# A change to a kernel

A Trainium2 kernel in raw Bass. Each change is traced through the code before it is run; then its result is given, and at the end why.

## The inputs

From the reference program:

~~~python
kernel_name = 'mk_gnn_resnorm_d1_gnn_r64_321fbf'
_drawn_inputs = setup_inputs
def setup_inputs(seed: int=0):
    np.random.seed(seed)
    _w = jnp.asarray
    def _rec_inputs():
        import jax
        import jax.numpy as jnp
        _gk = jax.random.key(seed)
        x = -0.000202 + 1 * jax.random.normal(jax.random.fold_in(_gk, 1), (100000, 256), jnp.float32)
        src = jax.random.randint(jax.random.fold_in(_gk, 2), (25000,), 0, 100000, jnp.int32)
        dst = jnp.minimum((100000 * jax.random.uniform(jax.random.fold_in(_gk, 3), (25000,)) ** 2.0).astype(jnp.int32), 99999)
        _o = jnp.argsort(dst, stable=True)
        src = src[_o]
        dst = dst[_o]
        return (x, src, dst)
    x, src, dst = _rec_inputs()
    def _L0_gnn_setup():
        import jax, jax.numpy as jnp
        import numpy as np
        N_NODES = 25000
        N_EDGES = 6250
        D = 256
        key = jax.random.key(seed)
        k1, k2, k3, k4, k5 = jax.random.split(key, 5)
        feat = jax.random.normal(k1, (N_NODES, D), dtype=jnp.float32)
        src = jax.random.randint(k2, (N_EDGES,), 0, N_NODES, dtype=jnp.int32)
        dst = jax.random.randint(k3, (N_EDGES,), 0, N_NODES, dtype=jnp.int32)
        a = float(np.sqrt(6.0 / (D + D)))
        W1 = jax.random.uniform(k4, (D, D), minval=-a, maxval=a, dtype=jnp.float32)
        W2 = jax.random.uniform(k5, (D, D), minval=-a, maxval=a, dtype=jnp.float32)
        b = jnp.zeros((D,), dtype=jnp.float32)
        return {'feat': feat, 'W1': W1, 'W2': W2, 'b': b, 'src': src, 'dst': dst}
    _L0_gnn_all = _L0_gnn_setup()
    _L0_gnn_in = {k: v for k, v in _L0_gnn_all.items() if k in ('W1', 'W2', 'b')}
    del _L0_gnn_all
    return {'x': x, 'src': src, 'dst': dst, 'L0_gnn_W1': _L0_gnn_in['W1'], 'L0_gnn_W2': _L0_gnn_in['W2'], 'L0_gnn_b': _L0_gnn_in['b']}
def setup_inputs(seed=0):
    import zlib
    import numpy as np
    out = dict(_drawn_inputs(seed))
    spreads = {'L0_gnn_b': (0.0, 0.1)}
    factors = {}
    for name, (base, spread) in spreads.items():
        noise = np.random.default_rng([zlib.crc32(name.encode()), seed]).standard_normal(out[name].shape)
        drawn = base * np.exp(spread * noise) if base else spread * noise
        out[name] = jnp.asarray(drawn.astype(out[name].dtype))
    for name, factor in factors.items():
        out[name] = (out[name] * factor).astype(out[name].dtype)
    return out
~~~

## The kernel

This version passes the check below.

~~~python
def gnn_resnorm(nc, x, src, dst, w1, w2, b, out):
    from contextlib import ExitStack
    import concourse.bass as bass
    from concourse import mybir
    F32, F16, BF16, I32 = mybir.dt.float32, mybir.dt.float16, mybir.dt.bfloat16, mybir.dt.int32
    ALU = mybir.AluOpType
    ACT = mybir.ActivationFunctionType
    P = 128
    N, D = x.shape
    E = src.shape[0]
    KB = D // P
    TE = P - 1
    USED = -(-E // TE)
    PAIRS = -(-USED // 2)
    TILES = 2 * PAIRS
    TOP = P
    REST = TILES - TOP
    E_LAST = E - (USED - 1) * TE
    LO = 2 * P
    HI = -(-N // LO)
    TABLE = LO * HI
    PAD_SRC = TABLE - 1
    PAD_DST = N + N // 2
    SKIP = 1 << 18
    ONE = N % LO * HI + N // LO
    LN_EPS = 1e-5
    SLOPE = 0.01
    assert PAD_SRC >= N and USED == TILES - 1
    R = 8
    ROWS = P * R
    CHUNKS = N // ROWS
    LEFT = N - CHUNKS * ROWS
    RL = 7
    PL = LEFT // RL
    STEPS = CHUNKS + 1
    NX = 7
    AHEAD = 3
    assert PL * RL == LEFT and PL <= P
    HT = 5
    BATCHES = -(-USED // HT)
    HB = 3
    PER_STEP = 8
    HC = HI + 1
    HI_DVE = 1
    LS = -(-BATCHES // PER_STEP)
    LT = 6
    LOOKS = TILES // LT
    NL = 11
    assert LOOKS * LT == TILES and LOOKS % NL == 0
    NF = 12
    XP, DP = 20, 34
    KX, KD = 2 * XP, 2 * DP
    EARLY = 12
    XLEAD, DLEAD = 28, DP - 2
    NM, NA, NZ, NS, NK = 3, 2, 2, 4, 3
    LAST = 9
    def batch(k):
        return range(HT * k, min(HT * (k + 1), USED))
    FIRST_PAIR, EVERY = LS + 27, 5
    order = []
    for c in range(STEPS + 2):
        order.append(("dense", c))
        if c >= FIRST_PAIR and (c - FIRST_PAIR) % EVERY == 0 and (c - FIRST_PAIR) // EVERY < EARLY:
            order.append(("pair", (c - FIRST_PAIR) // EVERY))
    pairs_in = sum(1 for kind, _ in order if kind == "pair")
    order += [("pair", q) for q in range(pairs_in, PAIRS + LAST + 1)]
    x_chunks = x[0:CHUNKS * ROWS, :].rearrange("(c p r) d -> c p (r d)", p=P, r=R)
    o_chunks = out[0:CHUNKS * ROWS, :].rearrange("(c p r) d -> c p (r d)", p=P, r=R)
    x_left = x[CHUNKS * ROWS:N, :].rearrange("(p r) d -> p (r d)", r=RL)
    o_left = out[CHUNKS * ROWS:N, :].rearrange("(p r) d -> p (r d)", r=RL)
    table = nc.dram_tensor("degree_root_table", (TABLE, 1), F32).ap()
    keys = nc.dram_tensor("edge_keys", (TILES * P,), F32).ap()
    ctx = ExitStack()
    with ctx:
        def sb(name, shape, dt=F32, stack=ctx):
            return stack.enter_context(nc.sbuf_tensor(name, shape, dt))
        def pb(name, shape, dt=F32):
            return ctx.enter_context(nc.psum_tensor(name, shape, dt))
        def sem(name):
            return ctx.enter_context(nc.semaphore(name))
        def sems(name, n):
            return [sem(f"{name}{k}") for k in range(n)]
        ident = sb("ident", [P, P])
        w_sb = sb("w_sb", [P, 2, KB, D])
        eps = sb("eps", [P, 1])
        ones3 = sb("ones3", [3, P], BF16)
        bias3 = sb("bias3", [3, 2, D], BF16)
        cols = sb("cols", [P, 3, TILES])
        tix = sb("tix", [P, TILES, 2], I32)
        first_ix = sb("first_ix", [P, NF], I32)
        rix = sb("rix", [P, TILES, 2], I32)
        six = sb("six", [P, TILES, 1], I32)
        look = sb("look", [P, TILES, 2])
        weight = sb("weight", [P, TILES])
        lk_p = sb("lk_p", [P, 2, LT])
        xy = sb("xy", [P, NX, R, D])
        bst = sb("bst", [P, 2, R, 6])
        mv = sb("mv", [P, NX, R, 2])
        std = sb("std", [P, NX, R])
        rstd = sb("rstd", [P, NX, R])
        nmr = sb("nmr", [P, NX, R])
        xd = sb("xd", [P, KD, D])
        ss = sb("ss", [P, NS, 2])
        nrm = sb("nrm", [P, NS, 2])
        nrc = sb("nrc", [P, NS, 2])
        unit = sb("unit", [P, NS, 2])
        est = sb("est", [P, NS, 2, 6])
        emv = sb("emv", [P, NS, 2, 2])
        esd = sb("esd", [P, NS, 2])
        ers = sb("ers", [P, NS, 2])
        enm = sb("enm", [P, NS, 2])
        with ExitStack() as shared:
            iota_i = sb("iota_i", [P, LO + HC], I32, stack=shared)
            bb = sb("bb", [P, D], stack=shared)
            csq = sb("csq", [P, D], stack=shared)
            cst = sb("cst", [P, D], stack=shared)
            cn = sb("cn", [P, 4], stack=shared)
            split_f = sb("split_f", [1, 2, D], stack=shared)
            split_h = sb("split_h", [1, 3, D], BF16, stack=shared)
            rows_i = sb("rows_i", [P, 3, 2, P], I32, stack=shared)
            rows_f = sb("rows_f", [P, 3, 2, P], stack=shared)
            rows_k = sb("rows_k", [P, 2, P], stack=shared)
            cols_i = sb("cols_i", [P, 2, TILES], I32, stack=shared)
            hilo_i = sb("hilo_i", [P, 2, 2, TILES], I32, stack=shared)
            same = sb("same", [P, TILES], stack=shared)
        xs = sb("xs", [P, KX, D])
        with ExitStack() as early:
            iota_h = sb("iota_h", [P, LO + HC], F16, stack=early)
            step_at = sb("step_at", [P, TILES], stack=early)
            hilo = sb("hilo", [P, 2, 2, TILES], stack=early)
            with ExitStack() as shared:
                oh_lo = sb("oh_lo", [P, HB, HT, LO], F16, stack=shared)
                oh_hi = sb("oh_hi", [P, HB, HT, HC], F16, stack=shared)
            with ExitStack() as shared:
                root = sb("root", [P, 2, HI], stack=shared)
                below = sb("below", [P, 2, HI], stack=shared)
        kr = sb("kr", [P, NK, 2, P])
        match = sb("match", [P, NM, 2, P])
        ab = sb("ab", [P, NA, 2, 2, KB, P])
        xdt = sb("xdt", [P, 2, 2, KB, P])
        z = sb("z", [P, NZ, 2, D])
        sq = sb("sq", [P, D])
        ps = [pb(f"ps{k}", [P, 512]) for k in range(8)]
        hist = ps[4:6]
        ps_s, ps_x, ps_c = ps[0:2], ps[2], ps[6][0:1, 0:D]
        ps_cst = ps[7][:, 0:D].rearrange("p (o d) -> p o d", o=1)
        ring = [k % 3 for k in range(pairs_in - 3)]
        ring += [3] + ring[-2:] + ring[-3:-2]
        while len(ring) < PAIRS:
            ring.append(ring[-4])
        ps_e = [(ps[3], ps[4], ps[5], ps[7])[k] for k in ring]
        first_on_cst = ring.index(3)
        s_zero = sem("s_zero")
        s_look_one = sem("s_look_one")
        s_ident = sem("s_ident")
        s_iota = sem("s_iota")
        s_rows = sem("s_rows")
        s_bias = sem("s_bias")
        s_w = sem("s_w")
        s_setup = sem("s_setup")
        s_leakyb = sem("s_leakyb")
        s_rows_f = sem("s_rows_f")
        s_keys = sem("s_keys")
        s_cols = sem("s_cols")
        s_csq = sem("s_csq")
        s_split = sem("s_split")
        s_bias3 = sem("s_bias3")
        s_first = sem("s_first")
        s_rix = sem("s_rix")
        s_lows = sem("s_lows")
        s_step_at = sem("s_step_at")
        s_highs = sem("s_highs")
        s_hist = sem("s_hist")
        s_clip = sem("s_clip")
        s_root = sem("s_root")
        s_table = sem("s_table")
        s_load = sems("s_load", NX)
        s_store = sems("s_store", NX)
        s_added = sem("s_added")
        s_bst = sem("s_bst")
        s_var = sem("s_var")
        s_std = sem("s_std")
        s_recip = sem("s_recip")
        s_rstd = sem("s_rstd")
        s_normed = sem("s_normed")
        s_look = sems("s_look", NL)
        s_lkp = sem("s_lkp")
        s_weight = sem("s_weight")
        s_xsin = sems("s_xsin", 8)
        s_xdin = sems("s_xdin", 8)
        s_kr = sems("s_kr", NK)
        s_match = sem("s_match")
        s_csum = sem("s_csum")
        s_carry = sem("s_carry")
        s_turned = sem("s_turned")
        s_xdt = sem("s_xdt")
        s_sums = sem("s_sums")
        s_ab = sem("s_ab")
        s_emb = sem("s_emb")
        s_z = sem("s_z")
        s_leaky = sem("s_leaky")
        s_sq = sem("s_sq")
        s_norm = sem("s_norm")
        s_clamp = sem("s_clamp")
        s_unit = sem("s_unit")
        s_y = sem("s_y")
        s_est = sem("s_est")
        s_evar = sem("s_evar")
        s_esd = sem("s_esd")
        s_ers = sem("s_ers")
        s_enm = sem("s_enm")
        s_done = sem("s_done")
        s_scat = sems("s_scat", 4)
        block = ctx.enter_context(nc.Block())
        def parts(c):
            return (PL, RL) if c == CHUNKS else (P, R)
        def is_chunk(c):
            return 0 <= c < STEPS
        def is_pair(q):
            return 0 <= q < PAIRS
        def sources_in(t):
            return s_xsin[t % 8], 16 * (min(t, USED - 1 - (USED - 1 - t) % 8) // 8 + 1)
        def dests_in(t):
            t = 8 if t == 0 else t
            return s_xdin[t % 8], 16 * (min(t, USED - 1 - (USED - 1 - t) % 8) // 8 + 1)
        @block.sync
        def _(sp):
            def load(c):
                slot = c % NX
                pc, rc = parts(c)
                if c >= NX:
                    sp.wait_ge(s_store[slot], 16 * (c // NX))
                sp.dma_start(xy[0:pc, slot, 0:rc, :].rearrange("p r d -> p (r d)"),
                             x_left if pc == PL else x_chunks[c]).then_inc(s_load[slot], 16)
            def load_keys(q):
                if q >= NK:
                    sp.wait_ge(s_match, q - NK + 1)
                sp.dma_start(kr[:, q % NK, :, :].rearrange("p t e -> p (t e)"),
                             keys[bass.ds(q * 2 * P, 2 * P)].rearrange("(o e) -> o e", o=1).to_broadcast([P, 2 * P])
                             ).then_inc(s_kr[q % NK], 16)
            with nc.allow_non_contiguous_dma(reason="a few columns of indices"):
                sp.dma_start(first_ix[:, :], bass.AP(tensor=dst.tensor, offset=TE - 1, ap=[[1, P], [TE, NF]])
                             ).then_inc(s_first, 16)
            sp.dma_start(bb[:, :], b.rearrange("(o d) -> o d", o=1).to_broadcast([P, D])).then_inc(s_bias, 16)
            sp.wait_ge(s_zero, 1)
            for k, (vec, on) in enumerate(((src, 0), (dst, 0), (dst, 1))):
                def shifted_rows(first, tiles, width):
                    return bass.AP(tensor=vec.tensor, offset=first * TE - 1 + on, ap=[[TE, tiles], [1, width]])
                sp.dma_start(rows_i[0:1, k, 0, 1 - on:P],
                             vec[0:P - 1 + on].rearrange("(o e) -> o e", o=1)).then_inc(s_rows, 16)
                sp.dma_start(rows_i[1:P, k, 0, :], shifted_rows(1, TOP - 1, P)).then_inc(s_rows, 16)
                sp.dma_start(rows_i[0:REST - 2, k, 1, :], shifted_rows(TOP, REST - 2, P)).then_inc(s_rows, 16)
                sp.dma_start(rows_i[REST - 2:REST - 1, k, 1, 0:E_LAST + 1 - on],
                             shifted_rows(USED - 1, 1, E_LAST + 1 - on)).then_inc(s_rows, 16)
            for c in range(AHEAD):
                load(c)
            sp.wait_ge(s_split, 1)
            for k in range(3):
                for h in range(2):
                    sp.dma_start(bias3[k:k + 1, h, :], split_h[0:1, k, :]).then_inc(s_bias3, 16)
            sp.wait_ge(s_rows_f, 2)
            sp.dma_start(keys[0:TOP * P].rearrange("(t e) -> t e", e=P), rows_k[:, 0, :]).then_inc(s_keys, 16)
            sp.dma_start(keys[TOP * P:TILES * P].rearrange("(t e) -> t e", e=P), rows_k[0:REST, 1, :]).then_inc(s_keys, 16)
            def dense_step(c):
                if is_chunk(c + AHEAD):
                    load(c + AHEAD)
            def pair_step(q):
                if is_pair(q + NK):
                    load_keys(q + NK)
            for kind, n in order:
                if kind == "dense":
                    if n == 6:
                        sp.dma_start(w_sb[:, 0, :, :], w1.rearrange("(k p) n -> p k n", p=P)).then_inc(s_w, 16)
                        sp.dma_start(w_sb[:, 1, :, :], w2.rearrange("(k p) n -> p k n", p=P)).then_inc(s_w, 16)
                        sp.wait_ge(s_keys, 32)
                    if n == LS + 2:
                        sp.wait_ge(s_table, 32)
                        sp.wait_ge(s_hist, BATCHES)
                        for q in range(NK):
                            load_keys(q)
                    dense_step(n)
                else:
                    pair_step(n)
            for slot in range(NX):
                sp.wait_ge(s_store[slot], 16 * (-(-(STEPS - slot) // NX)))
        @block.gpsimd
        def _(pool):
            nc.gpsimd.memset(rows_i[:, 0, :, :], PAD_SRC)
            nc.gpsimd.memset(rows_i[:, 1, :, :], PAD_DST)
            nc.gpsimd.memset(rows_i[:, 2, :, :], PAD_DST + 1)
            nc.gpsimd.memset(ones3[:, :], 1.0)
            nc.gpsimd.memset(eps[:, :], LN_EPS)
            nc.gpsimd.memset(ident[:, :], 0.0).then_inc(s_zero, 1)
            pool.wait_ge(s_zero, 1)
            nc.gpsimd.affine_select(out=ident[:, :], in_=ident[:, :], compare_op=ALU.not_equal, fill=1.0,
                                    base=0, pattern=[[-1, P]], channel_multiplier=1).then_inc(s_ident, 1)
            nc.gpsimd.iota(iota_i[:, 0:LO], pattern=[[1, LO]], base=0, channel_multiplier=0)
            nc.gpsimd.iota(iota_i[:, LO:LO + HC], pattern=[[1, HC]], base=-1, channel_multiplier=0).then_inc(s_iota, 1)
            last_row = pool.to_reg(N - 1)
            def gather_sources(p):
                if p >= XP:
                    pool.wait_ge(s_sums, p - XP + 1)
                for t in (2 * p, 2 * p + 1):
                    if t >= 8:
                        pool.wait_ge(s_xsin[t % 8], 16 * (t // 8))
                    if t >= USED:
                        continue
                    nc.gpsimd.indirect_dma_start(
                        xs[:, t % KX, :], None, x, bass.IndirectOffsetOnAxis(ap=rix[:, t, 0:1], axis=0)).then_inc(s_xsin[t % 8], 16)
            def gather_dests(p):
                if p >= DP:
                    pool.wait_ge(s_scat[(p - DP) % 4], 32 * ((p - DP) // 4 + 1))
                for t in (2 * p, 2 * p + 1):
                    if 1 <= t <= NF or t >= USED:
                        continue
                    if t >= 8:
                        pool.wait_ge(s_xdin[t % 8], 16 * (t // 8))
                    nc.gpsimd.indirect_dma_start(
                        xd[:, t % KD, :], None, x, bass.IndirectOffsetOnAxis(ap=rix[:, t, 1:2], axis=0)).then_inc(s_xdin[t % 8], 16)
            def look_up(g):
                if g >= NL:
                    pool.wait_ge(s_look[g % NL], 32 * LT * (g // NL))
                for t in range(LT * g, min(LT * (g + 1), USED)):
                    for k in range(2):
                        nc.gpsimd.indirect_dma_start(
                            look[:, t, k:k + 1], None, table,
                            bass.IndirectOffsetOnAxis(ap=tix[:, t, k:k + 1], axis=0)).then_inc(s_look[g % NL], 16)
            def scatter(p):
                pool.wait_ge(s_done, p + 1)
                if p >= 4:
                    pool.wait_ge(s_scat[p % 4], 32 * (p // 4))
                for t in (2 * p, 2 * p + 1):
                    if t >= USED:
                        continue
                    nc.gpsimd.indirect_dma_start(
                        out, bass.IndirectOffsetOnAxis(ap=six[:, t, 0:1], axis=0), xd[:, t % KD, :], None,
                        bounds_check=last_row, oob_is_err=False).then_inc(s_scat[p % 4], 16)
            pool.wait_ge(s_first, 16)
            for t in range(1, NF + 1):
                if t > 8:
                    pool.wait_ge(s_xdin[t % 8], 16 * (t // 8))
                nc.gpsimd.indirect_dma_start(
                    xd[:, t % KD, :], None, x, bass.IndirectOffsetOnAxis(ap=first_ix[:, t - 1:t], axis=0)
                ).then_inc(s_xdin[t % 8], 16)
            pool.wait_ge(s_rix, 2)
            pool.wait_ge(s_keys, 32)
            pool.wait_ge(s_bias3, 96)
            for p in range(XP):
                gather_sources(p)
                gather_dests(p)
            for p in range(XP, DP):
                gather_dests(p)
            pool.wait_ge(s_table, 32)
            more = XP
            for g in range(LOOKS):
                look_up(g)
                if g >= 13 and g % 2 == 1 and more < XLEAD + 2:
                    gather_sources(more)
                    more += 1
            assert more == XLEAD + 2
            for slot in range(NX):
                pool.wait_ge(s_store[slot], 16 * (-(-(STEPS - slot) // NX)))
            for p in range(PAIRS):
                scatter(p)
                if p >= 2 and is_pair(p + XLEAD):
                    gather_sources(p + XLEAD)
                if p >= 2 and is_pair(p + DLEAD):
                    gather_dests(p + DLEAD)
            for slot in range(4):
                pool.wait_ge(s_scat[slot], 32 * (-(-(PAIRS - slot) // 4)) - (16 if slot == (PAIRS - 1) % 4 else 0))
        @block.scalar
        def _(act):
            act.wait_ge(s_leakyb, 1)
            nc.scalar.activation(csq[:, :], cst[:, :], ACT.Square, accum_out=cn[:, 0:1]).then_inc(s_csq, 1)
            act.wait_ge(s_csq, 1)
            nc.scalar.activation(cn[:, 1:2], cn[:, 0:1], ACT.Sqrt).then_inc(s_csq, 1)
            def dense_norm(c, first, last):
                slot = c % NX
                pc, rc = parts(c)
                if first == 0:
                    act.wait_ge(s_rstd, c + 1)
                for r in range(first, min(last, rc)):
                    ins = nc.scalar.activation(xy[0:pc, slot, r, :], xy[0:pc, slot, r, :], ACT.Identity,
                                               scale=rstd[0:pc, slot, r:r + 1], bias=nmr[0:pc, slot, r:r + 1])
                if last == R:
                    ins.then_inc(s_normed, 1)
            def dense_std(c):
                slot = c % NX
                pc, rc = parts(c)
                act.wait_ge(s_var, c + 1)
                nc.scalar.activation(std[0:pc, slot, 0:rc], mv[0:pc, slot, 0:rc, 1], ACT.Sqrt,
                                     bias=eps[0:pc, :]).then_inc(s_std, 1)
            def store(c):
                slot = c % NX
                pc, rc = parts(c)
                act.wait_ge(s_normed, c + 1)
                act.dma_start(o_left if pc == PL else o_chunks[c],
                              xy[0:pc, slot, 0:rc, :].rearrange("p r d -> p (r d)")).then_inc(s_store[slot], 16)
            def highs(k):
                if k == 0:
                    act.wait_ge(s_step_at, 1)
                if k >= HB:
                    act.wait_ge(s_hist, k - HB + 1)
                for t in batch(k):
                    if t % HT >= HI_DVE:
                        last = nc.scalar.activation(oh_hi[:, k % HB, t % HT, :], iota_h[:, LO:LO + HC], ACT.Sign,
                                                    bias=step_at[:, t:t + 1])
                last.then_inc(s_highs, 1)
            def dense_step(c):
                counted = range(PER_STEP * c, min(PER_STEP * (c + 1), BATCHES)) if c >= 0 else range(0)
                for k in counted[:len(counted) // 2]:
                    highs(k)
                if is_chunk(c - 2):
                    dense_norm(c - 2, 0, R - 3)
                if is_chunk(c - 1):
                    dense_std(c - 1)
                if is_chunk(c - 2):
                    dense_norm(c - 2, R - 3, R)
                    store(c - 2)
                for k in counted[len(counted) // 2:]:
                    highs(k)
            def table_root():
                act.wait_ge(s_clip, 1)
                nc.scalar.activation(root[:, :, :], root[:, :, :], ACT.Sqrt).then_inc(s_root, 1)
                act.wait_ge(s_root, 1)
                for m in range(2):
                    act.dma_start(table[m * P * HI:(m + 1) * P * HI, :].rearrange("(l h) o -> l (h o)", h=HI),
                                  root[:, m, :]).then_inc(s_table, 16)
            def carry(t):
                act.wait_ge(s_csum, t + 1)
                act.wait_ge(*sources_in(t + 1))
                nc.scalar.activation(xs[0:1, (t + 1) % KX, :], ps_c, ACT.Copy).then_inc(s_carry, 1)
            def copy_turned(q):
                act.wait_ge(s_turned, q + 1)
                if q >= 2:
                    act.wait_ge(s_ab, q - 1)
                nc.scalar.activation(xdt[:, q % 2, :, :, :].rearrange("p h k e -> p (h k e)"), ps_x[:, :],
                                     ACT.Copy).then_inc(s_xdt, 1)
            def copy_emb(q):
                act.wait_ge(s_emb, q + 1)
                if q >= NZ:
                    act.wait_ge(s_leaky, q - NZ + 1)
                nc.scalar.activation(z[:, q % NZ, :, :].rearrange("p h d -> p (h d)"), ps_e[q][:, :],
                                     ACT.Copy).then_inc(s_z, 1)
            def squares(q):
                act.wait_ge(s_leaky, q + 1)
                if q >= NS:
                    act.wait_ge(s_norm, q - NS + 1)
                for h in range(2):
                    if h or q:
                        act.wait_ge(s_sq, 2 * q + h)
                    nc.scalar.activation(sq[:, :], ps_e[q][:, h * D:(h + 1) * D], ACT.Square,
                                         accum_out=ss[:, q % NS, h:h + 1]).then_inc(s_sq, 1)
            def norms(q):
                act.wait_ge(s_sq, 2 * q + 2)
                if q >= NS:
                    act.wait_ge(s_clamp, q - NS + 1)
                nc.scalar.activation(nrm[:, q % NS, :], ss[:, q % NS, :], ACT.Sqrt).then_inc(s_norm, 1)
            def edge_std(q):
                act.wait_ge(s_evar, q + 1)
                if q >= NS:
                    act.wait_ge(s_ers, q - NS + 1)
                nc.scalar.activation(esd[:, q % NS, :], emv[:, q % NS, :, 1], ACT.Sqrt, bias=eps[:, :]).then_inc(s_esd, 1)
            def edge_norm(q):
                act.wait_ge(s_enm, q + 1)
                for h in range(2):
                    t = (2 * q + h) % KD
                    ins = nc.scalar.activation(xd[:, t, :], xd[:, t, :], ACT.Identity,
                                               scale=ers[:, q % NS, h:h + 1], bias=enm[:, q % NS, h:h + 1])
                ins.then_inc(s_done, 1)
            def pair_step(q):
                if is_pair(q - 4):
                    copy_emb(q - 4)
                if is_pair(q):
                    carry(2 * q)
                if is_pair(q - 5):
                    squares(q - 5)
                if is_pair(q - 8):
                    edge_std(q - 8)
                if is_pair(q) and q < PAIRS - 1:
                    carry(2 * q + 1)
                if is_pair(q):
                    copy_turned(q)
                if is_pair(q - 9):
                    edge_norm(q - 9)
                if is_pair(q - 5):
                    norms(q - 5)
            for kind, n in order:
                if kind == "dense":
                    if n == LS + 1:
                        table_root()
                    dense_step(n)
                else:
                    pair_step(n)
        @block.vector
        def _(dve):
            done = [0]
            def setup(ins):
                done[0] += 1
                ins.then_inc(s_setup, 1)
                dve.wait_ge(s_setup, done[0])
            nc.vector.memset(look[:, USED:TILES, :], 1.0)
            dve.wait_ge(s_bias, 16)
            setup(nc.vector.tensor_copy(split_h[:, 0, :], bb[0:1, :]))
            nc.vector.scalar_tensor_tensor(out=cst[:, :], in0=bb[:, :], scalar=SLOPE, in1=bb[:, :],
                                           op0=ALU.mult, op1=ALU.max).then_inc(s_leakyb, 1)
            setup(nc.vector.tensor_tensor(split_f[:, 0, :], bb[0:1, :], split_h[:, 0, :], ALU.subtract))
            setup(nc.vector.tensor_copy(split_h[:, 1, :], split_f[:, 0, :]))
            setup(nc.vector.tensor_tensor(split_f[:, 1, :], split_f[:, 0, :], split_h[:, 1, :], ALU.subtract))
            nc.vector.tensor_copy(split_h[:, 2, :], split_f[:, 1, :]).then_inc(s_split, 1)
            dve.wait_ge(s_iota, 1)
            setup(nc.vector.tensor_copy(iota_h[:, :], iota_i[:, :]))
            dve.wait_ge(s_csq, 2)
            setup(nc.vector.tensor_scalar(cn[:, 2:3], cn[:, 1:2], 1e-12, None, ALU.max))
            setup(nc.vector.reciprocal(cn[:, 3:4], cn[:, 2:3]))
            setup(nc.vector.tensor_scalar(ps_cst[:, 0, :], cst[:, :], cn[:, 3:4], None, ALU.mult))
            dve.wait_ge(s_rows, 12 * 16)
            nc.vector.tensor_copy(rows_f[:, :, :, :], rows_i[:, :, :, :]).then_inc(s_rows_f, 1)
            dve.wait_ge(s_rows_f, 1)
            setup(nc.vector.tensor_copy(rows_k[:, :, 1:P], rows_f[:, 1, :, 1:P]))
            nc.vector.tensor_copy(rows_k[:, :, 0:1], rows_f[:, 1, :, P - 1:P]).then_inc(s_rows_f, 1)
            dve.wait_ge(s_cols, 6)
            setup(nc.vector.tensor_copy(cols[:, 0:2, :].rearrange("p k t -> p (k t)"), ps[0][:, 0:2 * TILES]))
            setup(nc.vector.tensor_copy(cols[:, 2, :], ps[1][:, 0:TILES]))
            setup(nc.vector.memset(cols[0:1, 0, :], float(PAD_SRC)))
            nc.vector.tensor_copy(cols_i[:, :, :], cols[:, 0:2, :])
            nc.vector.tensor_scalar(rix[:, :, 0], cols[:, 0, :], float(N - 1), None, ALU.min)
            nc.vector.tensor_scalar(rix[:, :, 1], cols[:, 1, :], float(N - 1), None, ALU.min)
            setup(nc.vector.tensor_tensor(same[:, :], cols[:, 1, :], cols[:, 2, :], ALU.is_equal))
            setup(nc.vector.memset(same[0:1, :], 1.0))
            nc.vector.scalar_tensor_tensor(out=six[:, :, 0], in0=same[:, :], scalar=float(SKIP),
                                           in1=cols[:, 1, :], op0=ALU.mult, op1=ALU.add).then_inc(s_rix, 1)
            nc.vector.tensor_scalar(hilo_i[:, 0, :, :], cols_i[:, :, :], LO - 1, None, ALU.bitwise_and)
            setup(nc.vector.tensor_scalar(hilo_i[:, 1, :, :], cols_i[:, :, :], LO.bit_length() - 1, None,
                                          ALU.logical_shift_right))
            nc.vector.tensor_copy(hilo[:, :, :, :], hilo_i[:, :, :, :]).then_inc(s_rix, 1)
            dve.wait_ge(s_rix, 2)
            nc.vector.tensor_scalar(step_at[:, :], hilo[:, 1, 0, :], -1.0, 0.5, ALU.mult, ALU.add).then_inc(s_step_at, 1)
            def table_indices():
                for k in range(2):
                    last = nc.vector.scalar_tensor_tensor(out=tix[:, :, k], in0=hilo[:, 0, k, :], scalar=float(HI),
                                                          in1=hilo[:, 1, k, :], op0=ALU.mult, op1=ALU.add)
                setup(last)
                setup(nc.vector.memset(tix[0:1, :, :], ONE))
            def one_hots(k):
                if k >= HB:
                    dve.wait_ge(s_hist, k - HB + 1)
                for t in batch(k):
                    if t % HT < HI_DVE:
                        nc.vector.tensor_scalar(oh_hi[:, k % HB, t % HT, :], iota_h[:, LO:LO + HC], hilo[:, 1, 0, t:t + 1],
                                                2.0, ALU.is_ge, ALU.mult)
                    last = nc.vector.tensor_scalar(oh_lo[:, k % HB, t % HT, :], iota_h[:, 0:LO], hilo[:, 0, 0, t:t + 1],
                                                   None, ALU.is_equal)
                last.then_inc(s_lows, 1)
            def clip():
                dve.wait_ge(s_hist, BATCHES)
                for m in range(2):
                    last = nc.vector.tensor_scalar(below[:, m, :], hist[m][:, 0:HI], 0.5, None, ALU.mult)
                setup(last)
                for m in range(2):
                    last = nc.vector.scalar_tensor_tensor(out=root[:, m, :], in0=hist[m][:, 1:HC], scalar=0.5,
                                                          in1=below[:, m, :], op0=ALU.mult, op1=ALU.subtract)
                setup(last)
                nc.vector.tensor_scalar(root[:, :, :], root[:, :, :], 1.0, None, ALU.max).then_inc(s_clip, 1)
            def dense_step(c):
                counted = range(PER_STEP * c, min(PER_STEP * (c + 1), BATCHES)) if c >= 0 else range(0)
                if is_chunk(c):
                    slot = c % NX
                    pc, rc = parts(c)
                    dve.wait_ge(s_load[slot], 16 * (c // NX + 1))
                    rows = xy[0:pc, slot, 0:rc, :]
                    nc.vector.tensor_tensor(rows, rows, ps_cst[0:pc, :, :].to_broadcast([pc, rc, D]),
                                            ALU.add).then_inc(s_added, 1)
                for k in counted[:len(counted) // 2]:
                    one_hots(k)
                if is_chunk(c - 1):
                    slot = (c - 1) % NX
                    pc, rc = parts(c - 1)
                    dve.wait_ge(s_bst, c)
                    for r in range(rc):
                        last = nc.vector.bn_aggr(mv[0:pc, slot, r, :], bst[0:pc, (c - 1) % 2, r, :])
                    last.then_inc(s_var, 1)
                row_sums(c, 0, R - 3)
                if not counted:
                    recip(c - 1)
                row_sums(c, R - 3, R)
                for k in counted[len(counted) // 2:]:
                    one_hots(k)
                if counted:
                    recip(c - 1)
                if is_chunk(c - 1):
                    slot = (c - 1) % NX
                    pc, rc = parts(c - 1)
                    dve.wait_ge(s_recip, c)
                    nc.vector.scalar_tensor_tensor(
                        out=nmr[0:pc, slot, 0:rc], in0=mv[0:pc, slot, 0:rc, 0], scalar=-1.0,
                        in1=rstd[0:pc, slot, 0:rc], op0=ALU.mult, op1=ALU.mult).then_inc(s_rstd, 1)
            def row_sums(c, first, last):
                if is_chunk(c):
                    slot = c % NX
                    pc, rc = parts(c)
                    if first == 0:
                        dve.wait_ge(s_added, c + 1)
                    for r in range(first, min(last, rc)):
                        ins = nc.vector.bn_stats(bst[0:pc, c % 2, r, :], xy[0:pc, slot, r, :])
                    if last == R:
                        ins.then_inc(s_bst, 1)
            def recip(c):
                if is_chunk(c):
                    slot = c % NX
                    pc, rc = parts(c)
                    dve.wait_ge(s_std, c + 1)
                    nc.vector.reciprocal(rstd[0:pc, slot, 0:rc], std[0:pc, slot, 0:rc]).then_inc(s_recip, 1)
            def edge_weights(g):
                dve.wait_ge(s_look[g % NL], 32 * (LT * (g // NL + 1) - (1 if g == LOOKS - 1 else 0)))
                if g >= 2:
                    dve.wait_ge(s_weight, g - 1)
                nc.vector.tensor_tensor(lk_p[:, g % 2, :], look[:, LT * g:LT * (g + 1), 0], look[:, LT * g:LT * (g + 1), 1],
                                        ALU.mult).then_inc(s_lkp, 1)
            def edge_weights_end(g):
                dve.wait_ge(s_lkp, g + 1)
                nc.vector.reciprocal(weight[:, LT * g:LT * (g + 1)], lk_p[:, g % 2, :]).then_inc(s_weight, 1)
            def match_keys(q):
                dve.wait_ge(s_kr[q % NK], 16 * (q // NK + 1))
                dve.wait_ge(s_weight, (2 * q + 1) // LT + 1)
                if q >= NM:
                    dve.wait_ge(s_sums, q - NM + 1)
                for h in range(2):
                    t = 2 * q + h
                    last = nc.vector.tensor_scalar(match[:, q % NM, h, :], kr[:, q % NK, h, :], cols[:, 1, t:t + 1],
                                                   weight[:, t:t + 1], ALU.is_equal, ALU.mult)
                last.then_inc(s_match, 1)
            def combine(q):
                dve.wait_ge(s_sums, q + 1)
                dve.wait_ge(s_xdt, q + 1)
                if q >= NA:
                    dve.wait_ge(s_emb, q - NA + 1)
                flat = "p h k e -> p (h k e)"
                turned = xdt[:, q % 2, :, :, :].rearrange(flat)
                nc.vector.tensor_tensor(ab[:, q % NA, 0, :, :, :].rearrange(flat), ps_s[q % 2][:, :], turned, ALU.add)
                nc.vector.tensor_tensor(ab[:, q % NA, 1, :, :, :].rearrange(flat), ps_s[q % 2][:, :], turned,
                                        ALU.mult).then_inc(s_ab, 1)
            def pair_step(q):
                need = {(2 * p + 1) // LT for p in (q + 3,) if is_pair(p)} if q > 0 else {0, 1}
                need = [g for g in sorted(need) if g not in weighed]
                weighed.update(need)
                for g in need:
                    edge_weights(g)
                if is_pair(q - 6):
                    m = q - 6
                    dve.wait_ge(s_norm, m + 1)
                    if m >= NS:
                        dve.wait_ge(s_unit, m - NS + 1)
                    nc.vector.tensor_scalar(nrc[:, m % NS, :], nrm[:, m % NS, :], 1e-12, None, ALU.max).then_inc(s_clamp, 1)
                if is_pair(q - 9):
                    m = q - 9
                    dve.wait_ge(s_esd, m + 1)
                    if m >= NS:
                        dve.wait_ge(s_done, m - NS + 1)
                    nc.vector.reciprocal(ers[:, m % NS, :], esd[:, m % NS, :]).then_inc(s_ers, 1)
                for g in need:
                    edge_weights_end(g)
                if q == 0:
                    match_keys(0)
                if is_pair(q + 1):
                    match_keys(q + 1)
                if is_pair(q - 6):
                    m = q - 6
                    dve.wait_ge(s_clamp, m + 1)
                    if m >= NS:
                        dve.wait_ge(s_y, m - NS + 1)
                    nc.vector.reciprocal(unit[:, m % NS, :], nrc[:, m % NS, :]).then_inc(s_unit, 1)
                if is_pair(q - 9):
                    m = q - 9
                    dve.wait_ge(s_ers, m + 1)
                    nc.vector.scalar_tensor_tensor(out=enm[:, m % NS, :], in0=emv[:, m % NS, :, 0], scalar=-1.0,
                                                   in1=ers[:, m % NS, :], op0=ALU.mult, op1=ALU.mult).then_inc(s_enm, 1)
                if is_pair(q - 5):
                    m = q - 5
                    dve.wait_ge(s_z, m + 1)
                    nc.vector.scalar_tensor_tensor(out=ps_e[m][:, :], in0=ps_e[m][:, :], scalar=SLOPE,
                                                   in1=z[:, m % NZ, :, :].rearrange("p h d -> p (h d)"), op0=ALU.mult,
                                                   op1=ALU.max).then_inc(s_leaky, 1)
                if is_pair(q - 2):
                    combine(q - 2)
                if is_pair(q - 8):
                    m = q - 8
                    dve.wait_ge(s_est, m + 1)
                    if m >= NS:
                        dve.wait_ge(s_enm, m - NS + 1)
                        dve.wait_ge(s_esd, m - NS + 1)
                    for h in range(2):
                        last = nc.vector.bn_aggr(emv[:, m % NS, h, :], est[:, m % NS, h, :])
                    last.then_inc(s_evar, 1)
                if is_pair(q - 6):
                    m = q - 6
                    dve.wait_ge(s_unit, m + 1)
                    for h in range(2):
                        t = (2 * m + h) % KD
                        last = nc.vector.scalar_tensor_tensor(out=xd[:, t, :], in0=ps_e[m][:, h * D:(h + 1) * D],
                                                              scalar=unit[:, m % NS, h:h + 1], in1=xd[:, t, :],
                                                              op0=ALU.mult, op1=ALU.add)
                    last.then_inc(s_y, 1)
                if is_pair(q - 7):
                    m = q - 7
                    dve.wait_ge(s_y, m + 1)
                    if m >= NS:
                        dve.wait_ge(s_evar, m - NS + 1)
                    for h in range(2):
                        last = nc.vector.bn_stats(est[:, m % NS, h, :], xd[:, (2 * m + h) % KD, :])
                    last.then_inc(s_est, 1)
            weighed = set()
            for kind, n in order:
                if kind == "dense":
                    if n == LS:
                        table_indices()
                        clip()
                    dense_step(n)
                else:
                    pair_step(n)
        @block.tensor
        def _(pe):
            pe.wait_ge(s_rows_f, 1)
            pe.wait_ge(s_ident, 1)
            for k in range(3):
                bank, at = (ps[0], k * TILES) if k < 2 else (ps[1], 0)
                nc.tensor.transpose(bank[:, at:at + TOP], rows_f[:, k, 0, :], ident[:, :]).then_inc(s_cols, 1)
                nc.tensor.transpose(bank[:, at + TOP:at + TILES], rows_f[0:REST, k, 1, :],
                                    ident[0:REST, 0:REST]).then_inc(s_cols, 1)
            for k in range(BATCHES):
                pe.wait_ge(s_lows, k + 1)
                pe.wait_ge(s_highs, k + 1)
                for t in batch(k):
                    for m in range(2):
                        ins = nc.tensor.matmul(hist[m][:, 0:HC], oh_lo[:, k % HB, t % HT, m * P:(m + 1) * P],
                                               oh_hi[:, k % HB, t % HT, :], start=t == 0, stop=t == USED - 1)
                ins.then_inc(s_hist, 1)
            def carried(t):
                pe.wait_ge(*sources_in(t))
                if t >= 1:
                    pe.wait_ge(s_carry, t)
                nc.tensor.matmul(ps_c, match[:, t // 2 % NM, t % 2, 0:1], xs[:, t % KX, :],
                                 start=True, stop=True).then_inc(s_csum, 1)
            def sums(t):
                q, h = t // 2, t % 2
                if h == 0 and q >= 2:
                    pe.wait_ge(s_ab, q - 1)
                if t == TILES - 1:
                    pe.wait_ge(s_carry, t)
                for k in range(KB):
                    at = (h * KB + k) * P
                    last = nc.tensor.matmul(ps_s[q % 2][:, at:at + P], xs[:, t % KX, k * P:(k + 1) * P],
                                            match[:, q % NM, h, :], start=True, stop=True)
                if h == 1:
                    last.then_inc(s_sums, 1)
            def turn(q):
                if q >= 1:
                    pe.wait_ge(s_xdt, q)
                for h in range(2):
                    t = 2 * q + h
                    pe.wait_ge(*dests_in(t))
                    for k in range(KB):
                        at = (h * KB + k) * P
                        last = nc.tensor.transpose(ps_x[:, at:at + P], xd[:, t % KD, k * P:(k + 1) * P], ident[:, :])
                last.then_inc(s_turned, 1)
            def products(q):
                pe.wait_ge(s_ab, q + 1)
                if ring[q] in ring[:q]:
                    pe.wait_ge(s_y, max(k for k in range(q) if ring[k] == ring[q]) + 1)
                if q == first_on_cst:
                    pe.wait_ge(s_added, STEPS)
                nc.tensor.matmul(ps_e[q][:, :], ones3[:, :], bias3[:, :, :].rearrange("p h d -> p (h d)"),
                                 start=True, stop=False)
                for h in range(2):
                    acc = ps_e[q][:, h * D:(h + 1) * D]
                    for m in range(2):
                        for k in range(KB):
                            last = nc.tensor.matmul(acc, ab[:, q % NA, m, h, k, :], w_sb[:, m, k, :],
                                                    start=False, stop=(h == 1 and m == 1 and k == KB - 1))
                last.then_inc(s_emb, 1)
            def pair_step(q):
                if is_pair(q):
                    pe.wait_ge(s_match, q + 1)
                    carried(2 * q)
                if is_pair(q - 1):
                    sums(2 * (q - 1))
                    sums(2 * (q - 1) + 1)
                if is_pair(q):
                    turn(q)
                if is_pair(q) and q < PAIRS - 1:
                    carried(2 * q + 1)
                if is_pair(q - 3):
                    products(q - 3)
            pe.wait_ge(s_w, 32)
            pe.wait_ge(s_bias3, 96)
            pe.wait_ge(s_clip, 1)
            for kind, n in order:
                if kind == "pair":
                    pair_step(n)
_INS = ['x', 'src', 'dst', 'L0_gnn_W1', 'L0_gnn_W2', 'L0_gnn_b']
_OUTS = [((100000, 256), 'float32')]
def kernel(**inputs):
    import numpy as _np
    import concourse.bacc as _bacc
    from concourse import mybir as _mybir
    from concourse.bass_utils import run_bass_kernel_spmd as _run
    nc = _bacc.Bacc("TRN2", target_bir_lowering=False, num_devices=1)
    arrays, args = {}, []
    for name in _INS:
        a = _np.ascontiguousarray(inputs[name])
        arrays[f"in_{name}_dram"] = a
        args.append(nc.dram_tensor(f"in_{name}_dram", a.shape, _mybir.dt.from_np(a.dtype), kind="ExternalInput").ap())
    for i, (shape, dtype) in enumerate(_OUTS):
        dt = _mybir.dt.from_np(_np.dtype(dtype))
        args.append(nc.dram_tensor(f"out_{i}_dram", shape, dt, kind="ExternalOutput").ap())
    gnn_resnorm(nc, *args)
    r = _run(nc, [arrays], core_ids=[0])
    got = tuple(r.results[0][f"out_{i}_dram"] for i in range(len(_OUTS)))
    return got[0]
~~~

## The check

Each version is built for the chip and then run in the instruction-level simulator with its race detector on. The run must end, and the outputs must be finite and agree with the reference within bounds. A version can fail by a data race, a semaphore race, a deadlock, NaN or inf, wrong values, a read of memory that it has not written, or a refusal by the build. The simulator fills memory that was never written with NaN and refuses most reads of bytes that still belong to an earlier tile.

## Change 1, to the kernel above

~~~diff
--- before.py
+++ after.py
@@ -15,6 +15,7 @@
     TILES = 2 * PAIRS
     TOP = P
     REST = TILES - TOP
+    FULL = 64
     E_LAST = E - (USED - 1) * TE
     LO = 2 * P
     HI = -(-N // LO)
@@ -39,15 +40,15 @@
     HT = 5
     BATCHES = -(-USED // HT)
     HB = 3
-    PER_STEP = 8
+    PER_STEP = 6
     HC = HI + 1
-    HI_DVE = 1
+    HI_DVE = (0, 3)
     LS = -(-BATCHES // PER_STEP)
     LT = 6
     LOOKS = TILES // LT
     NL = 11
     assert LOOKS * LT == TILES and LOOKS % NL == 0
-    NF = 12
+    NF = 15
     XP, DP = 20, 34
     KX, KD = 2 * XP, 2 * DP
     EARLY = 12
@@ -151,6 +152,7 @@
         ps_e = [(ps[3], ps[4], ps[5], ps[7])[k] for k in ring]
         first_on_cst = ring.index(3)
         s_zero = sem("s_zero")
+        s_pads = sem("s_pads")
         s_look_one = sem("s_look_one")
         s_ident = sem("s_ident")
         s_iota = sem("s_iota")
@@ -241,17 +243,23 @@
             with nc.allow_non_contiguous_dma(reason="a few columns of indices"):
                 sp.dma_start(first_ix[:, :], bass.AP(tensor=dst.tensor, offset=TE - 1, ap=[[1, P], [TE, NF]])
                              ).then_inc(s_first, 16)
+            vecs = ((src, 0), (dst, 0), (dst, 1))
+            def shifted_rows(k, first, tiles, width):
+                vec, on = vecs[k]
+                return bass.AP(tensor=vec.tensor, offset=first * TE - 1 + on, ap=[[TE, tiles], [1, width]])
+            for k in range(3):
+                sp.dma_start(rows_i[:, k, 0, :], shifted_rows(k, 1, TOP, P)).then_inc(s_rows, 16)
+            for k in range(3):
+                sp.dma_start(rows_i[0:FULL, k, 1, :], shifted_rows(k, TOP + 1, FULL, P)).then_inc(s_rows, 16)
             sp.dma_start(bb[:, :], b.rearrange("(o d) -> o d", o=1).to_broadcast([P, D])).then_inc(s_bias, 16)
-            sp.wait_ge(s_zero, 1)
-            for k, (vec, on) in enumerate(((src, 0), (dst, 0), (dst, 1))):
-                def shifted_rows(first, tiles, width):
-                    return bass.AP(tensor=vec.tensor, offset=first * TE - 1 + on, ap=[[TE, tiles], [1, width]])
-                sp.dma_start(rows_i[0:1, k, 0, 1 - on:P],
+            sp.wait_ge(s_pads, 3)
+            for k, (vec, on) in enumerate(vecs):
+                last = USED - 1 - (TOP + 1)
+                sp.dma_start(rows_i[FULL:last, k, 1, :], shifted_rows(k, TOP + 1 + FULL, last - FULL, P)).then_inc(s_rows, 16)
+                sp.dma_start(rows_i[last:last + 1, k, 1, 0:E_LAST + 1 - on],
+                             shifted_rows(k, USED - 1, 1, E_LAST + 1 - on)).then_inc(s_rows, 16)
+                sp.dma_start(rows_i[REST - 1:REST, k, 1, 1 - on:P],
                              vec[0:P - 1 + on].rearrange("(o e) -> o e", o=1)).then_inc(s_rows, 16)
-                sp.dma_start(rows_i[1:P, k, 0, :], shifted_rows(1, TOP - 1, P)).then_inc(s_rows, 16)
-                sp.dma_start(rows_i[0:REST - 2, k, 1, :], shifted_rows(TOP, REST - 2, P)).then_inc(s_rows, 16)
-                sp.dma_start(rows_i[REST - 2:REST - 1, k, 1, 0:E_LAST + 1 - on],
-                             shifted_rows(USED - 1, 1, E_LAST + 1 - on)).then_inc(s_rows, 16)
             for c in range(AHEAD):
                 load(c)
             sp.wait_ge(s_split, 1)
@@ -259,8 +267,10 @@
                 for h in range(2):
                     sp.dma_start(bias3[k:k + 1, h, :], split_h[0:1, k, :]).then_inc(s_bias3, 16)
             sp.wait_ge(s_rows_f, 2)
-            sp.dma_start(keys[0:TOP * P].rearrange("(t e) -> t e", e=P), rows_k[:, 0, :]).then_inc(s_keys, 16)
-            sp.dma_start(keys[TOP * P:TILES * P].rearrange("(t e) -> t e", e=P), rows_k[0:REST, 1, :]).then_inc(s_keys, 16)
+            sp.dma_start(keys[P:(TOP + 1) * P].rearrange("(t e) -> t e", e=P), rows_k[:, 0, :]).then_inc(s_keys, 16)
+            sp.dma_start(keys[(TOP + 1) * P:TILES * P].rearrange("(t e) -> t e", e=P),
+                         rows_k[0:REST - 1, 1, :]).then_inc(s_keys, 16)
+            sp.dma_start(keys[0:P].rearrange("(t e) -> t e", e=P), rows_k[REST - 1:REST, 1, :]).then_inc(s_keys, 16)
             def dense_step(c):
                 if is_chunk(c + AHEAD):
                     load(c + AHEAD)
@@ -272,7 +282,7 @@
                     if n == 6:
                         sp.dma_start(w_sb[:, 0, :, :], w1.rearrange("(k p) n -> p k n", p=P)).then_inc(s_w, 16)
                         sp.dma_start(w_sb[:, 1, :, :], w2.rearrange("(k p) n -> p k n", p=P)).then_inc(s_w, 16)
-                        sp.wait_ge(s_keys, 32)
+                        sp.wait_ge(s_keys, 48)
                     if n == LS + 2:
                         sp.wait_ge(s_table, 32)
                         sp.wait_ge(s_hist, BATCHES)
@@ -285,9 +295,6 @@
                 sp.wait_ge(s_store[slot], 16 * (-(-(STEPS - slot) // NX)))
         @block.gpsimd
         def _(pool):
-            nc.gpsimd.memset(rows_i[:, 0, :, :], PAD_SRC)
-            nc.gpsimd.memset(rows_i[:, 1, :, :], PAD_DST)
-            nc.gpsimd.memset(rows_i[:, 2, :, :], PAD_DST + 1)
             nc.gpsimd.memset(ones3[:, :], 1.0)
             nc.gpsimd.memset(eps[:, :], LN_EPS)
             nc.gpsimd.memset(ident[:, :], 0.0).then_inc(s_zero, 1)
@@ -343,7 +350,7 @@
                     xd[:, t % KD, :], None, x, bass.IndirectOffsetOnAxis(ap=first_ix[:, t - 1:t], axis=0)
                 ).then_inc(s_xdin[t % 8], 16)
             pool.wait_ge(s_rix, 2)
-            pool.wait_ge(s_keys, 32)
+            pool.wait_ge(s_keys, 48)
             pool.wait_ge(s_bias3, 96)
             for p in range(XP):
                 gather_sources(p)
@@ -402,7 +409,7 @@
                 if k >= HB:
                     act.wait_ge(s_hist, k - HB + 1)
                 for t in batch(k):
-                    if t % HT >= HI_DVE:
+                    if t % HT not in HI_DVE:
                         last = nc.scalar.activation(oh_hi[:, k % HB, t % HT, :], iota_h[:, LO:LO + HC], ACT.Sign,
                                                     bias=step_at[:, t:t + 1])
                 last.then_inc(s_highs, 1)
@@ -499,6 +506,8 @@
                 done[0] += 1
                 ins.then_inc(s_setup, 1)
                 dve.wait_ge(s_setup, done[0])
+            for k, pad in enumerate((PAD_SRC, PAD_DST, PAD_DST + 1)):
+                nc.vector.memset(rows_i[FULL:P, k, 1, :], pad).then_inc(s_pads, 1)
             nc.vector.memset(look[:, USED:TILES, :], 1.0)
             dve.wait_ge(s_bias, 16)
             setup(nc.vector.tensor_copy(split_h[:, 0, :], bb[0:1, :]))
@@ -514,14 +523,17 @@
             setup(nc.vector.tensor_scalar(cn[:, 2:3], cn[:, 1:2], 1e-12, None, ALU.max))
             setup(nc.vector.reciprocal(cn[:, 3:4], cn[:, 2:3]))
             setup(nc.vector.tensor_scalar(ps_cst[:, 0, :], cst[:, :], cn[:, 3:4], None, ALU.mult))
-            dve.wait_ge(s_rows, 12 * 16)
+            dve.wait_ge(s_rows, 15 * 16)
             nc.vector.tensor_copy(rows_f[:, :, :, :], rows_i[:, :, :, :]).then_inc(s_rows_f, 1)
             dve.wait_ge(s_rows_f, 1)
             setup(nc.vector.tensor_copy(rows_k[:, :, 1:P], rows_f[:, 1, :, 1:P]))
             nc.vector.tensor_copy(rows_k[:, :, 0:1], rows_f[:, 1, :, P - 1:P]).then_inc(s_rows_f, 1)
             dve.wait_ge(s_cols, 6)
-            setup(nc.vector.tensor_copy(cols[:, 0:2, :].rearrange("p k t -> p (k t)"), ps[0][:, 0:2 * TILES]))
-            setup(nc.vector.tensor_copy(cols[:, 2, :], ps[1][:, 0:TILES]))
+            turned = ps[0][:, 0:2 * TILES].rearrange("p (k t) -> p k t", k=2)
+            nc.vector.tensor_copy(cols[:, 0:2, 1:TILES], turned[:, :, 0:TILES - 1])
+            nc.vector.tensor_copy(cols[:, 0:2, 0:1], turned[:, :, TILES - 1:TILES])
+            nc.vector.tensor_copy(cols[:, 2, 1:TILES], ps[1][:, 0:TILES - 1])
+            setup(nc.vector.tensor_copy(cols[:, 2, 0:1], ps[1][:, TILES - 1:TILES]))
             setup(nc.vector.memset(cols[0:1, 0, :], float(PAD_SRC)))
             nc.vector.tensor_copy(cols_i[:, :, :], cols[:, 0:2, :])
             nc.vector.tensor_scalar(rix[:, :, 0], cols[:, 0, :], float(N - 1), None, ALU.min)
@@ -546,7 +558,7 @@
                 if k >= HB:
                     dve.wait_ge(s_hist, k - HB + 1)
                 for t in batch(k):
-                    if t % HT < HI_DVE:
+                    if t % HT in HI_DVE:
                         nc.vector.tensor_scalar(oh_hi[:, k % HB, t % HT, :], iota_h[:, LO:LO + HC], hilo[:, 1, 0, t:t + 1],
                                                 2.0, ALU.is_ge, ALU.mult)
                     last = nc.vector.tensor_scalar(oh_lo[:, k % HB, t % HT, :], iota_h[:, 0:LO], hilo[:, 0, 0, t:t + 1],
~~~

### Trace

1. The diff, hunk by hunk.
 - `FULL = 64` is added. `PER_STEP` goes 8→6, `HI_DVE` becomes `(0, 3)`, and `NF` goes 12→15 (`first_ix`, first `xd` gathers, `s_xdin`).
 - A semaphore `s_pads` is added.
 - SP: the row loads are re-laid so that `rows_i` holds tiles 1..197 and then tile 0. `wait_ge(s_zero, 1)` becomes `wait_ge(s_pads, 3)`.
 - SP: `keys` is stored by three DMAs, and the waits on `s_keys` go to 48 (SP and Pool).
 - Pool: three memsets of `rows_i` leave. DVE: three memsets of `rows_i[FULL:P, k, 1, :]` arrive.
 - ACT `highs` and DVE `one_hots` split the columns by membership in `HI_DVE`.
 - DVE: the `s_rows` wait goes to 240, and four copies build `cols` from `ps[0]` and `ps[1]`.

2. Constants. USED = 197, PAIRS = 99, TILES = 198, REST = 70, E_LAST = 25000 − 196·127 = 108, BATCHES = 40. LS goes from 5 to ceil(40/6) = 7, FIRST_PAIR is 34, and the twelfth early pair falls at 34 + 55 = 89, under 100. So `pairs_in` stays 12 and `ring` is unchanged.

3. Row contents. `shifted_rows(k, 1, TOP, P)` puts tiles 1..128 in half 0; the highest element is 128·127 − 1 + 1 + 127 = 16383. Half 1 rows 0..63 hold tiles 129..192, with a highest element of 24511. `last = 197 − 1 − 129 = 67`, so rows 64..66 hold tiles 193..195, up to 24892. Row 67 holds tile 196: width 109 from 24891, or 108 from 24892, both ending at 24999. Row 68 stays pad (tile 197), and row 69 holds tile 0 with lane 0 pad for k = 0, 1. All reads are inside the 25000 elements.

4. Is any byte of `rows_i` unwritten before `tensor_copy(rows_f, rows_i)`? Half 0 is covered by DMA on 128 partitions, half 1 rows 0..63 by DMA, and rows 64..127 by the DVE memsets. The DMA count is 3 + 3 + 9 = 15, which is `15 * 16`. Pad values up to 150001 are below 2^24, so they are exact in int32 by way of fp32. All bytes are written.

5. Can a pad memset land over a loaded row? The first six DMAs touch half 0 or rows 0..63, disjoint from the memsets. The nine later ones touch rows 64..67 and 69 and follow `sp.wait_ge(s_pads, 3)`. Three DVE increments are the only source of that value, and the DVE issues them before any wait, so there is neither a race nor a stall.

6. The dropped SP wait on `s_zero` also used to carry order from the Pool memsets of `eps`, `ones3` and `ident`. Who orders `eps` before the ACT bias read now? Pool waits on `s_zero` itself before `affine_select`, then issues the iotas, whose last does `then_inc(s_iota, 1)`. The DVE does `wait_ge(s_iota, 1)` before any dense step, and ACT's `dense_std` waits on `s_var` from the DVE. `ident` and `ones3` reach PE through `s_ident`. The Trainium skill (GPSIMD reference) warns that consecutive Pool instructions are no barrier between cores; here an explicit semaphore wait stands between them, and that closes it.

7. Tile order afterwards. PE transposes give column i for i < 128 (tile i+1) and column 128 + r for half 1 row r (tile 129 + r, r ≤ 68); row 69 goes to column 197. `cols[:, 0:2, 1:TILES]` takes `turned[:, :, 0:197]`, which makes tile i+1 = column i, and index 0 takes column 197, tile 0. The same holds for `cols[:, 2]` from `ps[1]`. Columns 0..395 of `ps[0]` are 1584 bytes, inside one bank. PE has finished with both banks by `s_cols` 6.

8. Are the first three copies finished when `cols` is read? `setup` waits for the fourth. The skill calls the VectorE queue strict FIFO, and its drain rule starts the next instruction after the earlier pipeline empties, so the fourth's completion follows the others. The memset on `cols[0:1, 0, :]` comes after that wait.

9. `keys`. Rows of half 0 go to `keys[P:129P]`, 69 rows of half 1 go to `keys[129P:198P]`, and row 69 goes to `keys[0:P]`. Sizes are 128, 69 and 1 tiles, which make 198. Three DMAs give 48. SP waits for 48 at step 6 and reads `keys` at step LS + 2 = 9. Pool waits for 48 before the `xs` gathers that overlay `rows_k`. Both are covered.

10. `NF = 15`. `first_ix[p, j] = dst[126 + p + 127j]`, the edge of tile j+1 lane p, up to element 2031. The loop runs t = 1..15; t = 9..15 wait for 16 on slots 1..7, given by tiles 1..7. Does t = 16 hang? It is issued in `gather_dests(8)` and waits 32 on slot 0: tile 8 gave 16, and tile 0, issued unguarded in `gather_dests(0)`, gave 16. Tiles 0 and 8 add to one semaphore unordered, but `dests_in` maps 0 to 8 and asks for 32, so no wait reads a mixed 16. `gather_dests(7)` skips both 14 and 15, and t = 17 waits 32 on slot 1 from tiles 1 and 9.

11. Column split. In a full batch the DVE writes columns 0 and 3 of `oh_hi`, and ACT writes 1, 2, 4. The last batch, 39, has t = 195 (column 0, DVE) and 196 (column 1, ACT), so `last` in `highs` is always set afresh. DVE values are 0/2 and ACT's Sign gives ±1; both step by 2 at the same column, and `clip` uses half the difference, so counts agree. Column 3 is written after the `s_hist` wait for the buffer and before the `oh_lo` that raises `s_lows`; PE waits for both semaphores.

12. Does six per step deadlock? In step c the halves are 6c..6c+2 and 6c+3..6c+5. DVE's k = 6c+5 needs `s_hist` ≥ 6c+3, that is batches through 6c+2, whose highs are in ACT's first half. ACT's `dense_std(c-1)` needs `s_var` c, which DVE raises after its first half. DVE's `recip` comes after its second half and needs that std. Step 6 holds 36..39, two and two. No cycle.

13. Shifted points. `clip` at DVE step 7 needs highs 39 from ACT step 6, whose earlier waits are met by DVE steps 5 and 6. `table_root` comes at ACT step 8, before SP's step 9 wait; by then chunks 0..11 are requested, enough for DVE step 8. `kr`, over the old one-hot memory, loads after `s_table` 32 and `s_hist` 40.

14. Space. Permanent tensors come to 143,672 bytes, `xs` 40,960 and the early group 24,696, so the peak is 209,328 against about 212,800. `first_ix` grew by 12 bytes, and alignment of small tensors takes a few hundred more at most.

15. Forecast. No fault stands. The riskiest access is the row loads over memory now padded by DVE, closed by `sp.wait_ge(s_pads, 3)` and `dve.wait_ge(s_rows, 15 * 16)`. The lost `s_zero` path to `eps` is replaced by the one through `s_iota`. A pass is expected.

Verdict before the run: it passes the check (chance of passing: 90 in 100).

### Result

The version passed the check. It also gave the right result on a Trainium2 chip.

## Why change 1 passed

A near version failed with a data race:

~~~text
RaceCondition: Serialization hazard (Pool instruction with Q7 core 0 writing SBUF partitions 64-79 then Pool instruction with Q7 core 4 writing SBUF partitions 64-79): the earlier instruction is Pool instruction #7 and engine Pool is only synchronized with Pool instructions through #4 when the current instruction issues; two Q7 cores both reading, or both writing, the same 16 SBUF partitions at the same time can corrupt data and hang the Pool engine (seen on trn2 hardware). Make the Pool engine wait for the earlier instruction's completion before it issues the current one.
Earlier instruction:
[cut]
~~~

From that version to this one:

~~~diff
--- before.py
+++ after.py
@@ -153,4 +153,5 @@
         first_on_cst = ring.index(3)
         s_zero = sem("s_zero")
+        s_pads = sem("s_pads")
         s_look_one = sem("s_look_one")
         s_ident = sem("s_ident")
@@ -252,5 +253,5 @@
                 sp.dma_start(rows_i[0:FULL, k, 1, :], shifted_rows(k, TOP + 1, FULL, P)).then_inc(s_rows, 16)
             sp.dma_start(bb[:, :], b.rearrange("(o d) -> o d", o=1).to_broadcast([P, D])).then_inc(s_bias, 16)
-            sp.wait_ge(s_zero, 1)
+            sp.wait_ge(s_pads, 3)
             for k, (vec, on) in enumerate(vecs):
                 last = USED - 1 - (TOP + 1)
@@ -295,9 +296,7 @@
         @block.gpsimd
         def _(pool):
-            for k, pad in enumerate((PAD_SRC, PAD_DST, PAD_DST + 1)):
-                nc.gpsimd.memset(rows_i[FULL:P, k, 1, :], pad)
-            nc.gpsimd.memset(ident[:, :], 0.0).then_inc(s_zero, 1)
             nc.gpsimd.memset(ones3[:, :], 1.0)
             nc.gpsimd.memset(eps[:, :], LN_EPS)
+            nc.gpsimd.memset(ident[:, :], 0.0).then_inc(s_zero, 1)
             pool.wait_ge(s_zero, 1)
             nc.gpsimd.affine_select(out=ident[:, :], in_=ident[:, :], compare_op=ALU.not_equal, fill=1.0,
@@ -508,4 +507,6 @@
                 ins.then_inc(s_setup, 1)
                 dve.wait_ge(s_setup, done[0])
+            for k, pad in enumerate((PAD_SRC, PAD_DST, PAD_DST + 1)):
+                nc.vector.memset(rows_i[FULL:P, k, 1, :], pad).then_inc(s_pads, 1)
             nc.vector.memset(look[:, USED:TILES, :], 1.0)
             dve.wait_ge(s_bias, 16)
~~~

The place that could most easily break is the padding of `rows_i[FULL:P, k, 1, :]`, which now starts at partition 64. Here it runs on VectorE: `nc.vector.memset(rows_i[FULL:P, k, 1, :], pad).then_inc(s_pads, 1)`. The DMAs into rows 64 and up of half 1 wait on `sp.wait_ge(s_pads, 3)`, and `dve.wait_ge(s_rows, 15 * 16)` precedes the read.

In the near version the same memsets stood on Pool, directly before `nc.gpsimd.memset(ident[:, :], 0.0)`. A Pool operand that starts at partition 64 gives partitions 64-79 to core 0; one that starts at 0 gives them to core 4. The message names exactly those two cores, both writing 64-79. The pair is likely the last pad memset (#7) and the `ident` memset: no Pool wait stood between them, while `affine_select` follows a wait on `s_zero`.

The rule that two cores may not write the same 16 partitions unsynchronised comes from the message. The Trainium skill's GPSIMD reference adds that consecutive Pool instructions are no barrier between cores.

In this version every Pool memset, `ones3`, `eps` and `ident`, starts at partition 0, so each core keeps its own 16 partitions. The kernel before the change was protected the same way: its Pool memsets covered `rows_i` from partition 0.

The trace in hindsight. The forecast was right. Step 5 did the most: it closed the pads by `sp.wait_ge(s_pads, 3)` and placed them on DVE. Step 6 applied the Pool warning to `eps`, `ones3` and `ident`, but did not ask how cores are counted for an operand starting at partition 64, which is what the near version's message turns on. Step 15 likewise ranks the pads only by their order with the DMAs. Step 13 names the wrong memory: by the order of allocation the 3,072 bytes of `kr` lie over `iota_h` (1,296), `step_at` (792) and the first 960 bytes of `hilo`, not over `oh_lo` or `oh_hi`; the waits it names still cover the last readers of those tensors. Step 8 states the drain too broadly, since a VectorE instruction that is not held starts earlier; the in-order queue and the wait on the fourth copy carry its conclusion. The pass settles for this run the doubts of steps 10, 12 and 14: the two sources of `s_xdin` slot 0, the six batches per step, and the space of 209,328 bytes plus alignment.

To carry over. When a Pool memset is narrowed to start at a partition other than 0, recount which core writes which 16 partitions, and look for a Pool wait between it and its Pool neighbours that start elsewhere. Moving it to VectorE, as here, needs a VectorE increment that SP waits for before the DMAs that follow; here that is `s_pads`.
